# A change to a kernel

A Trainium2 kernel in raw Bass for eight cores. Each change is traced through the code before it is run; then its result is given, and at the end why.

## The inputs

From the reference program:

~~~python
kernel_name = 'mk_conv_attn_hybrid_d4_conv_nchw256_r4_e91ed0'
~~~

The reference program's inputs, by name, type and shape, before any split over the cores:

~~~text
x: float32 [4, 64, 32, 32]
L0_conv_ln1_w: float32 [2, 64]
L0_conv_ln1_b: float32 [2, 64]
L0_conv_in_proj_w: float32 [2, 256, 64]
L0_conv_conv_w: float32 [2, 128, 1, 3, 3]
L0_conv_conv_b: float32 [2, 128]
L0_conv_x_proj_w: float32 [2, 4, 36, 128]
L0_conv_dt_proj_w: float32 [2, 4, 128, 4]
L0_conv_dt_proj_b: float32 [2, 4, 128]
L0_conv_A_log: float32 [2, 512, 16]
L0_conv_Ds: float32 [2, 512]
L0_conv_out_norm_w: float32 [2, 128]
L0_conv_out_norm_b: float32 [2, 128]
L0_conv_out_proj_w: float32 [2, 64, 128]
L1_conv_w_reduce: float32 [16, 64]
L1_conv_b_reduce: float32 [16]
L1_conv_w_span: float32 [144, 16]
L1_conv_b_span: float32 [144]
L2_attn_Wh: float32 [64, 16]
L2_attn_bh: float32 [16]
L2_attn_Wl: float32 [64, 16]
L2_attn_bl: float32 [16]
L2_attn_Wg: float32 [64, 64]
L2_attn_bg: float32 [64]
L2_ffn_Wr: float32 [64, 8]
L2_ffn_br: float32 [8]
L2_ffn_ln_g: float32 [8, 64]
L2_ffn_ln_b: float32 [8, 64]
L2_ffn_W1: float32 [8, 64, 256]
L2_ffn_b1: float32 [8, 256]
L2_ffn_W2: float32 [8, 256, 64]
L2_ffn_b2: float32 [8, 64]
L3_attn_Wq: float32 [64, 32]
L3_attn_Wv: float32 [64, 32]
L3_attn_Vw: float32 [32]
L3_ffn_gate_w: float32 [16, 64]
L3_ffn_lattice_weights: float32 [16, 64, 64]
L3_ffn_out_w: float32 [64, 64]
L3_ffn_out_b: float32 [64]
L3_ffn_ln_g: float32 [64]
L3_ffn_ln_b: float32 [64]
~~~

## The kernel

This version passes the check below. Parts that the changes do not touch are left out, as marked.

~~~python
from contextlib import ExitStack
import concourse.bass as bass
from concourse import mybir
F32 = mybir.dt.float32
BF16 = mybir.dt.bfloat16
F32R = mybir.dt.float32r
ACT = mybir.ActivationFunctionType
ALU = mybir.AluOpType
AX = mybir.AxisListType
CORES, B, C, HW = 8, 4, 64, 32
SHARERS = CORES // B
L = HW * HW
HALF = L // 2
RUN = 4
MINE = HALF // SHARERS
PADW = HW + 2
LAYERS, DI, NS, KD, R = 2, 128, 16, 4, 4
DH = DI // 2
MS = NS // 2
PAIRS = KD * MS
UNITS = 2 * PAIRS
ORDER = (0, 2, 1, 3)
TAPS, PE_TAPS, ACT_TAPS = 9, 3, 3
# ... lines 24 to 27 left out
TB = L // 128
# ... lines 29 to 33 left out
SKIP_PAIRS = (8, 10)
BLOCKS = (1, 3, 2, 0)
LOADS = PAIRS
TURNED = tuple(range(0, PAIRS, 2))
def nth_unit(n):
    pair, dh = divmod(n, 2)
    t, j = divmod(pair, PAIRS)
    return t * PAIRS + j // 2 * 2 + dh + 1
# ... lines 42 to 47 stand in the diff
        out[name] = (at, rows, cols, row0)
        at += cols
    return out, at
ENTRY, ENTRY_COLS = columns([
    ("in_x", 128, DI, 0), ("in_z", 128, DI, 0), ("dt_down", R, KD * DI, 0), ("dt_up", R, KD * DI, 0),
# ... lines 53 to 75 left out
        self.sem, self.per = sem, per
    def at(self, turn=0, j=None):
        return turn * self.per + (self.per if j is None else j)
def program(nc, x, entry_w, layer_w, shared_w, pick_w, select_w, out):
    ctx = ExitStack()
    with ctx:
        def sb(name, shape, dt=F32):
            return ctx.enter_context(nc.sbuf_tensor(name, shape, dt))
        def pb(name):
            return ctx.enter_context(nc.psum_tensor(name, [128, L], F32))
        def flag(name, per=1):
            return Flag(ctx.enter_context(nc.semaphore(name)), per)
        EW = [sb(f"entry_weights_{i}", [128, ENTRY_COLS]) for i in range(LAYERS)]
        LW = [sb(f"layer_weights_{i}", [128, LAYER_COLS]) for i in range(LAYERS)]
# ... lines 90 to 96 stand in the diff
            at, rows, cols, row0 = (ENTRY if name in ENTRY else LAYER)[name]
            table = (EW if name in ENTRY else LW)[layer]
            return table[row0:row0 + rows, at + a:at + (cols if n is None else a + n)]
        def sw(name, a=0, n=None):
            at, rows, cols, row0 = SHARED[name]
            return SW[row0:row0 + rows, at + a:at + (cols if n is None else a + n)]
        xs = sb("xs", [C, L])
# ... lines 104 to 110 left out
        parts = sb("parts", [128, 2, L], F32R)
        W_dt = sb("W_dt", [DI, LAYERS, KD * DI])
        soft, delta = sb("soft", [DI, 4, L]), sb("delta", [DI, KD, L])
        lqhk = sb("lqhk", [128, 2, L])
        step_low, step_high = lqhk, delta
        du_high, du_low = soft[:, 0:2, :], soft[:, 2:4, :]
# ... lines 117 to 129 left out
        du_turned = padded[:, 1:1 + HW, 1:1 + HW]
# ... lines 131 to 141 left out
        own = slice(0, C), slice(C, 128)
# ... lines 143 to 170 left out
        P_y, P_b, P_c, P_m = pb("P_y"), pb("P_b"), pb("P_c"), pb("P_m")
# ... lines 172 to 182 left out
        def turned_part(b, q):
            at = b * 128 + q * DH
            return turned_drive[:, :, at:at + DH].rearrange("p h (r c) -> p h r c", c=HW)
        def du_block(b):
            rows = 128 // HW
            return du_turned[:, b * rows:(b + 1) * rows].rearrange("p (h r) c -> p h r c", h=2)
        def image(ap):
            return ap.rearrange("p (a b) -> p a b", b=HW)
# ... lines 191 to 219 left out
        act_tap, pool_tap = flag("act_tap", 2 * ACT_TAPS), flag("pool_tap", 2 * (ACT_TAPS - 1))
        conv_mm, u_ready, col_ready = flag("conv_mm", 2), flag("u_ready", 2), flag("col_ready")
        pick_out = flag("pick_out")
        proj_mm, part_row, part_col = flag("proj_mm", 2), flag("part_row"), flag("part_col")
# ... lines 224 to 231 stand in the diff
        du_mm, du_act, du_half = flag("du_mm", KD + 1), flag("du_act", KD), flag("du_half")
        scaled, scaled_half, drive_turned = flag("scaled", PAIRS // 2), flag("scaled_half"), flag("drive_turned", PAIRS)
        c_mm, slot_in = flag("c_mm", PAIRS // 2), [flag(f"slot_in_{i}") for i in range(3)]
# ... lines 235 to 240 stand in the diff
            t, i = divmod(load, LOADS)
            pair = t * PAIRS + (i - 1 if i % 2 else i + 1)
            return (pool_multiplied.sem, nth_pair(pair)) if i % 2 else (drive_out.sem, nth_unit(2 * pair + 1))
        y_out = flag("y_out", 3)
# ... lines 245 to 300 left out
        def _(sp):
            sp.dma_start(xs[:], x).then_inc(x_in.sem, 16)
            sp.dma_start(SW[:, 0:SCAN_COLS], shared_w[:, 0:SCAN_COLS]).then_inc(early_in.sem, 16)
            sp.dma_start(EW[0][:], entry_w[0]).then_inc(layer_in[0].sem, 16)
            sp.dma_start(LW[0][:], layer_w[0]).then_inc(layer_in[0].sem, 16)
            sp.dma_start(pick_in, pick_w).then_inc(pick_arrived.sem, 16)
            sp.dma_start(EW[1][:], entry_w[1]).then_inc(layer_in[1].sem, 16)
            sp.dma_start(LW[1][:], layer_w[1]).then_inc(layer_in[1].sem, 16)
            sp.dma_start(pick[:], select_w).then_inc(late_in.sem, 16)
            sp.dma_start(SW[:, SCAN_COLS:], shared_w[:, SCAN_COLS:]).then_inc(late_in.sem, 16)
            lower, upper = slice(0, DH), slice(DH, DI)
# ... lines 312 to 319 stand in the diff
                    if i % 16 == 0:
                        sp.wait_ge(bc_written.sem, bc_written.at(t, 16 * (i // 16 + 1)))
                    if load >= 3:
                        sp.wait_ge(*used(load - 3))
                    for q, rows in enumerate((lower, upper)):
                        row = bc_store[t, kk // 2, 2 * NS * (i % 2) + NS * (kk % 2) + q * MS + m, :]
                        sp.dma_start(slots[load % 3][rows], row.unsqueeze(0).broadcast_to([DH, L])).then_inc(
                            slot_in[load % 3].sem, 16)
                def spread_steps(kk):
                    g, i = t * KD + kk, kk % 2
                    sp.wait_ge(delta_out.sem, delta_out.at(t, kk + 2))
                    if g >= 2:
                        sp.wait_ge(exp_out.sem, (g - 1) * 2 * MS)
                    for rows in (lower, upper):
# ... lines 334 to 356 stand in the diff
                for i in range(4, LOADS):
                    load_rows(i)
                    kk = i // 8
                    if i % 8 == 7 and kk + 1 < KD:
                        spread_steps(kk + 1)
                    if i % 8 == 0:
                        spread_du(kk)
# ... lines 364 to 366 left out
            sp.wait_ge(y_ready.sem, y_ready.at())
            sp.dma_start(out, result[:]).then_inc(stored.sem, 16)
            sp.wait_ge(stored.sem, 16)
        @block.gpsimd
        def _(pool):
            nc.gpsimd.memset(zeros[:], 0.0).then_inc(cleared.sem, 1)
            nc.gpsimd.memset(padded[:], 0.0).then_inc(cleared.sem, 1)
            for t in range(LAYERS):
# ... lines 375 to 381 left out
                def delta_u(kk):
                    g = t * KD + kk
                    pool.wait_ge(delta_out.sem, delta_out.at(t, kk + 2))
                    if g >= 2:
                        pool.wait_ge(drive_out.sem, (g - 1) * MS)
                    nc.gpsimd.tensor_tensor(du_high[:, kk % 2, :], delta[:, kk, :], (u_row if kk < 2 else u_col)[:],
# ... lines 388 to 399 stand in the diff
                                                slots[load % 3], ALU.mult).then_inc(drive_out.sem, 1)
                def times_c(j):
                    pair, load = t * PAIRS + j, t * LOADS + j + 1
                    pool.wait_ge(*landed(load))
                    for dh in range(2):
# ... lines 405 to 411 stand in the diff
                        delta_u(kk + 1)
                    times_c(j)
                    if j + 3 < PAIRS:
                        drives(j + 3)
            pool.wait_ge(scaled.sem, scaled.at(LAYERS - 1))
# ... lines 417 to 441 left out
            nc.gpsimd.tensor_tensor(W1_parts[1], sw("W1"), W1_parts[0], ALU.subtract).then_inc(weights_ready.sem, 1)
            pool.wait_ge(tap_out.sem, tap_out.at())
            nc.gpsimd.memset(w_parts, 0.0).then_inc(cleared.sem, 1)
            for h, rows in enumerate(own):
                pool.wait_ge(*((x_two.sem, h) if h else (cleared.sem, WEIGHTS)))
                pool.wait_ge(x_one.sem, h + 1)
                nc.gpsimd.tensor_tensor(x_parts[own[1 - h], h, :], normed2[rows], x_parts[rows, h, :],
                                        ALU.subtract).then_inc(x_two.sem, 1)
        @block.scalar
        def _(act):
# ... lines 452 to 454 left out
            def square(cen, done, turn, P, sq, pieces, banks):
                for h, part in enumerate(pieces):
                    act.wait_ge(cen.sem, cen.at(turn, h + 1))
                    nc.scalar.activation(sq[:, part], P[:, banks[h]], ACT.Square).then_inc(done.sem, 1)
            def inverse_root(var, root, turn, eps, P, rs, pieces, banks):
                for h, part in enumerate(pieces):
                    act.wait_ge(var.sem, var.at(turn, h + 1))
                    nc.scalar.activation(rs[:, part], P[:, banks[h]], ACT.Ln, bias=sw(eps)).then_inc(root.sem, 1)
                    act.wait_ge(root.sem, root.at(turn, 2 * h + 1))
                    nc.scalar.activation(rs[:, part], rs[:, part], ACT.Exp, scale=-0.5).then_inc(root.sem, 1)
# ... lines 465 to 468 left out
            for t in range(LAYERS):
                square(ln_cen, ln_sq, t, P_b, next_sq, halves, halves)
                if t == 0:
                    act.wait_ge(pick_arrived.sem, 16)
                    nc.scalar.copy(pick_bc[:].rearrange("p a b -> p (a b)"), pick_in).then_inc(pick_out.sem, 1)
# ... lines 474 to 482 left out
                for h in range(2):
                    act.wait_ge(pad_full.sem, pad_full.at(t, h + 1))
                    for i in range(ACT_TAPS):
                        dy, dx = divmod(PE_TAPS + i, 3)
                        r0 = dy + h * HW // 2
                        nc.scalar.activation(image(scaled_taps[h * ACT_TAPS + i]),
                                             padded[:, r0:r0 + HW // 2, dx:dx + HW], ACT.Identity,
                                             scale=lw(t, "conv_w", PE_TAPS + i, 1)).then_inc(act_tap.sem, 1)
                act.wait_ge(z_mm.sem, z_mm.at(t))
                nc.scalar.activation(zgate[:], P_m[:], ACT.Silu, bias=in_bias[:, t, 1:2]).then_inc(z_gate.sem, 1)
                if t == 0:
                    act.wait_ge(layer_in[1].sem, layer_in[1].at())
                    for j, name in enumerate(("in_x", "in_z")):
                        last = nc.scalar.activation(in_w[:, 1, j * DI:(j + 1) * DI], lw(1, name), ACT.Identity,
                                                    scale=lw(1, "ln1_w"))
                    last.then_inc(in_folded[1].sem, 1)
                    act.wait_ge(prep_mm[1].sem, 1)
                    take_prepared(nc.scalar.copy, 1, P_y).then_inc(prep_out[1].sem, 1)
# ... lines 501 to 509 left out
                if t:
                    act.wait_ge(high_step.sem, high_step.at(t - 1))
                else:
                    act.wait_ge(pick_out.sem, 1)
                for h, part in enumerate(halves):
                    act.wait_ge(dt_mm.sem, dt_mm.at(t, h + 1))
                    nc.scalar.activation(delta[:, 0, part], P_m[:, part], ACT.Softplus,
                                         bias=lw(t, "dt_b", ORDER[0], 1)).then_inc(delta_out.sem, 1)
                nc.scalar.preload_act_table_set("natural_log_exp_and_others")
                def softplus_rest():
                    nc.scalar.preload_act_table_set("softplus")
                    act.wait_ge(soft_in.sem, soft_in.at(t))
                    act.wait_ge(soft_last.sem, soft_last.at(t))
                    for kk in range(1, KD):
                        nc.scalar.activation(delta[:, kk, :], delta[:, kk, :], ACT.Softplus).then_inc(delta_out.sem, 1)
                    nc.scalar.preload_act_table_set("natural_log_exp_and_others")
                act.wait_ge(proj_mm.sem, proj_mm.at(t, 1))
# ... lines 527 to 543 stand in the diff
                act.wait_ge(b_out.sem, b_out.at(t, 1))
# ... lines 545 to 557 stand in the diff
                        act.wait_ge(scanned.sem, n - 3)
                    at = (dh * KD + ORDER[kk]) * MS + m
                    kept = j % 2 == 0 or n % UNITS == UNITS - 1
                    nc.scalar.activation((kept_decays if kept else spread_decays)[dh],
                                         step_high[:, kk, :] if dh else step_low[:, kk % 2, :], ACT.Exp,
                                         scale=A_neg[:, t, at:at + 1]).then_inc(exp_out.sem, 1)
                first = t * PAIRS
                decay_of(0, 0)
# ... lines 566 to 600 stand in the diff
                        nc.scalar.activation(skips, sw("ident"), ACT.Identity,
                                             scale=D_sum[:, t:t + 1]).then_inc(skip_sum.sem, 1)
                    if j == 2 * MS:
                        act.wait_ge(summed.sem, 2 * (first + 2 * MS))
                        nc.scalar.copy(ysum[:], P_y[:]).then_inc(y_out.sem, 1)
                    if j == 2 * MS + 4 and t + 1 < LAYERS:
                        rates(t + 1)
                    if j == 3 * MS:
                        act.wait_ge(y_out.sem, y_out.at(t, 1))
                        nc.scalar.activation(bias_z[:], zgate[:], ACT.Identity, scale=lw(t, "on_b")).then_inc(bz_out.sem, 1)
# ... lines 611 to 616 left out
            def top_exp_act(f, n):
                act.wait_ge(f.diff.sem, f.diff.at(f.turn))
                nc.scalar.activation(weight[:, 0:f.blocks * n], weight[:, 0:f.blocks * n], ACT.Exp).then_inc(f.exp.sem, 1)
            def top_turn_act(f):
                for h in range(2):
                    act.wait_ge(f.tr.sem, f.tr.at(f.turn, h + 1))
                    nc.scalar.copy(wT_parts[:, f.pieces[h]], P_m[0:96, f.banks[h]]).then_inc(f.wT.sem, 1)
            def exp_act(b):
                N = pair_keys(BLOCKS[b], 0)
# ... lines 626 to 628 left out
            def turned_act(b):
                N = pair_keys(BLOCKS[b], 0)
# ... lines 631 to 633 left out
                nc.scalar.copy(probT[:, 0:N], P_c[:, 0:N]).then_inc(sc_T.sem, 1)
# ... lines 635 to 643 left out
            nc.scalar.activation(col[:, 3, 0:1], P_b[:, 0:1], ACT.Ln, bias=sw("eps5")).then_inc(group_act.sem, 1)
            act.wait_ge(group_act.sem, LOGGED)
            nc.scalar.activation(col[:, 4, 0:1], col[:, 3, 0:1], ACT.Exp, scale=-0.5).then_inc(group_act.sem, 1)
# ... lines 647 to 649 left out
            for j, (to, P, bias) in enumerate(((hk, P_b, "bh"), (lq, P_m, "bl"))):
                act.wait_ge(lh_mm.sem, j + 1)
                nc.scalar.activation(to, P[:], ACT.Identity, bias=sw(bias)).then_inc(lh_out.sem, 1)
            def exp_turned(n):
# ... lines 654 to 656 left out
                nc.scalar.copy(expd_T[:, n % 2, :], P_m[:]).then_inc(s_T.sem, 1)
            def denominators(h):
                act.wait_ge(av_mm.sem, av_mm.at(0, (h + 1) * TB // 2))
                nc.scalar.activation(rs[own[0], halves[h]], P_y[own[1], halves[h]], ACT.Ln).then_inc(den.sem, 1)
                act.wait_ge(den.sem, den.at(0, 2 * h + 1))
                nc.scalar.activation(rs[own[0], halves[h]], rs[own[0], halves[h]], ACT.Exp,
                                     scale=-1.0).then_inc(den.sem, 1)
# ... lines 664 to 677 left out
            for h, rows in enumerate(own):
                nc.scalar.copy(x_parts[rows, h, :], normed2[rows]).then_inc(x_one.sem, 1)
# ... lines 680 to 692 left out
            def value_act(i):
                act.wait_ge(pair_in.sem, V_TWO if i else V_ONE)
                nc.scalar.copy(value4[:, halves[i]], P_b[:, halves[i]]).then_inc(v4_out.sem, 1)
# ... lines 696 to 700 left out
            for b, k in enumerate(BLOCKS):
                for s in range(PAIR_STEPS):
# ... lines 703 to 717 left out
                    if g == 2:
                        act.wait_ge(pair_in.sem, V_TOKENS)
                        nc.scalar.copy(u_col[:, 0:HALF], P_c[:, 0:HALF]).then_inc(vt_out.sem, 1)
# ... lines 721 to 728 left out
            for i, rows in enumerate(own):
                for half_rows in own:
                    last = nc.scalar.copy(twice[half_rows, i * MINE:(i + 1) * MINE], normed_mine[rows])
            last.then_inc(dup_out.sem, 1)
            top_exp_act(top_lat, E3)
            top_turn_act(top_lat)
# ... lines 735 to 745 stand in the diff
                    for j, name in enumerate(("in_x", "in_z")):
                        last = nc.vector.tensor_scalar(in_w[:, t, j * DI:(j + 1) * DI], lw(t, name), lw(t, "ln1_w"),
                                                       None, ALU.mult)
                    last.then_inc(in_folded[t].sem, 1)
                for h, part in enumerate(halves):
                    dve.wait_ge(ln_rs.sem, ln_rs.at(t, 2 * h + 2))
                    nc.vector.tensor_tensor(next_nrm[:, part], P_b[:, part], next_rs[:, part], ALU.mult).then_inc(ln_out.sem, 1)
# ... lines 753 to 755 left out
                else:
                    nc.vector.tensor_copy(xs[:], P_b[0:C]).then_inc(x_out.sem, 1)
# ... lines 758 to 782 left out
                nc.vector.tensor_copy(image(u_col[:]), turned(u_row[:])).then_inc(col_ready.sem, 1)
                dve.wait_ge(rate_exp.sem, rate_exp.at(t))
                nc.vector.tensor_scalar(A_neg[:, t, :], A_exp[:, t, :], -1.0, None, ALU.mult).then_inc(rate_out.sem, 1)
                if t:
                    dve.wait_ge(drive_out.sem, drive_out.at(t - 1))
                for h, part in enumerate(halves):
                    dve.wait_ge(delta_out.sem, delta_out.at(t, h + 1))
                    nc.vector.tensor_tensor(du_high[:, 0, part], delta[:, 0, part], u_row[:, part],
                                            ALU.mult).then_inc(du_dve.sem, 1)
# ... lines 792 to 799 stand in the diff
                dve.wait_ge(du_half.sem, du_half.at(t))
                if t:
                    dve.wait_ge(drive_turned.sem, drive_turned.at(t - 1))
                for b in range(TB // 2, TB):
                    for q in range(2):
                        n = b * 2 * NS + q * MS
                        last = nc.vector.tensor_scalar(
                            turned_part(b, q), du_block(b),
                            b_turned[:, 0, n:n + 1], None, ALU.mult)
                last.then_inc(scaled_half.sem, 1)
                def scan(back, pair, dh):
                    n = 2 * pair + dh
                    dve.wait_ge(exp_out.sem, n + 1)
# ... lines 813 to 819 stand in the diff
                        decay = kept
                    nc.vector.tensor_tensor_scan(
                        place(pair, dh)[:, back], decay[:, back], drive[:, back], 0.0,
                        ALU.mult, ALU.add).then_inc(scanned.sem, 1)
                def times_c(pair, dh, part=slice(None)):
                    dve.wait_ge(scanned.sem, 2 * pair + dh + 1)
                    dve.wait_ge(c_mm.sem, nth_pair(pair))
                    to = place(pair, dh)[:, part]
                    return nc.vector.tensor_tensor(to, to, P_c[:, part], ALU.mult)
                first, end = t * PAIRS, (t + 1) * PAIRS
                for j in TURNED:
                    back = slice(None, None, -1) if ORDER[j // MS] >= 2 else slice(None)
                    for dh in range(2):
                        scan(back, first + j, dh)
                    if j == 0:
                        dve.wait_ge(dt_mm.sem, dt_mm.at(t))
                        nc.vector.tensor_scalar(delta[:, KD - 1, :], P_c[:], lw(t, "dt_b", ORDER[KD - 1], 1), None,
                                                ALU.add).then_inc(soft_last.sem, 1)
                    for dh in range(2):
                        scan(back, first + j + 1, dh)
# ... lines 840 to 847 stand in the diff
                dve.wait_ge(y_out.sem, y_out.at(t, 1))
                for h, part in enumerate(halves):
                    nc.vector.tensor_tensor(image(ysum[:, part]), image(ysum[:, part]),
                                            turned(P_y[:])[:, h * HW // 2:(h + 1) * HW // 2],
# ... lines 852 to 869 left out
            def top_choose(f, n, bias, take):
# ... lines 871 to 883 left out
                nc.vector.tensor_tensor(by_block(weight, f, n), lg, largest(0), ALU.subtract).then_inc(f.diff.sem, 1)
                chosen, equal, before = (by_block(ap, f, n) for ap in (above, equals, rank))
# ... lines 886 to 894 left out
            def top_weights(f, n):
# ... lines 896 to 911 left out
                nc.vector.tensor_tensor(w_out[2], w, bf, ALU.subtract).then_inc(f.dve.sem, 1)
            def max_dve(b):
                base, N, P = 5 * b, pair_keys(BLOCKS[b], 0), (P_y, P_b)[b % 2]
# ... lines 915 to 918 left out
                nc.vector.tensor_reduce(col[:, 0, b:b + 1], P[:, 0:N], AX.X, ALU.max).then_inc(sc_dve.sem, 1)
# ... lines 920 to 947 left out
            nc.vector.scalar_tensor_tensor(hid[own[1]], P_m[own[1], 0:HALF], 0.0, hid[own[1]], ALU.max,
                                           ALU.subtract).then_inc(group_dve.sem, 1)
# ... lines 950 to 956 left out
            for part in quarters:
                nc.vector.tensor_tensor(X[:, part], X[:, part], P_y[:, part], ALU.add).then_inc(inv_out.sem, 1)
# ... lines 959 to 961 left out
            nc.vector.scalar_tensor_tensor(hk[rows], P_b[rows], sw("bh")[rows], hk[rows], ALU.add,
                                           ALU.subtract).then_inc(lh_two.sem, 1)
            dve.wait_ge(lh_out.sem, 2)
            for i, part in enumerate(halves):
                if i:
                    nc.vector.memset(g_one[:, :, own[1]], 1.0).then_inc(g_out.sem, 1)
                    dve.wait_ge(g_mm.sem, g_mm.at())
                    nc.vector.tensor_tensor(g_one[:, :, own[0]], P_c[:, 0:TB * C].rearrange("p (t c) -> p t c", t=TB),
                                            sw("bg").unsqueeze(1).broadcast_to([128, TB, C]), ALU.add).then_inc(g_out.sem, 1)
                for rows in (slice(32, 64), slice(96, 128)):
                    nc.vector.scalar_tensor_tensor(lq[rows, part], P_m[rows, part], sw("bl")[rows], lq[rows, part],
                                                   ALU.add, ALU.subtract).then_inc(lh_two.sem, 1)
            for n in range(TB):
                dve.wait_ge(s_mm.sem, s_mm.at(0, n + 1))
                nc.vector.tensor_reduce(col[:, 0, n:n + 1], (P_b, P_c)[n % 2][:], AX.X, ALU.max).then_inc(s_max.sem, 1)
                dve.wait_ge(s_max.sem, s_max.at(0, n + 1))
                nc.vector.tensor_scalar(col[:, 1, n:n + 1], col[:, 0, n:n + 1], -1.0, None, ALU.mult).then_inc(s_neg.sem, 1)
                if n == 1:
                    dve.wait_ge(fold_mm.sem, 1)
                    nc.vector.tensor_tensor(b1g[:], P_y[:, HALF:HALF + 2 * E2], sw("b1"), ALU.add).then_inc(folded.sem, 1)
# ... lines 982 to 1025 left out
            for b, k in enumerate(BLOCKS):
                for s in range(PAIR_STEPS):
# ... lines 1028 to 1042 left out
                    if b == 1 and s == 5:
                        dve.wait_ge(lattice_mm.sem, 1)
                        nc.vector.tensor_copy(sw("lattice"), P_c[:, HALF:2 * HALF]).then_inc(lattice_out.sem, 1)
# ... lines 1046 to 1074 left out
        def _(pe):
# ... lines 1076 to 1093 left out
            for t in range(LAYERS):
                if t == 0:
# ... lines 1096 to 1098 left out
                    for part in halves:
                        half(P_b, sw("same_center"), xs, part).then_inc(ln_cen.sem, 1)
                for h, part in enumerate(halves):
                    pe.wait_ge(ln_sq.sem, ln_sq.at(t, h + 1))
                    half(P_c, sw("mean_upper"), next_sq, part).then_inc(ln_var.sem, 1)
# ... lines 1104 to 1107 left out
                for h, part in enumerate(halves):
                    pe.wait_ge(ln_out.sem, ln_out.at(t, h + 1))
                    half(P_c, in_w[:, t, 0:DI], next_nrm, part).then_inc(x_mm.sem, 1)
# ... lines 1111 to 1115 left out
                for h in range(2):
                    for tap in range(PE_TAPS):
                        dy, dx = divmod(tap, 3)
                        r0 = dy + h * HW // 2
                        last = nc.tensor.matmul(
                            P_b[:, halves[h]], lw(t, "conv", tap * DI, DI),
                            padded[:, r0:r0 + HW // 2, dx:dx + HW],
                            start=tap == 0, stop=tap == PE_TAPS - 1)
                    last.then_inc(conv_mm.sem, 1)
# ... lines 1125 to 1133 stand in the diff
                def turn_du(kk, P, blocks):
                    for b in blocks:
                        last = nc.tensor.transpose(P[:, b * 128:b * 128 + 128],
                                                   du_high[:, kk % 2, b * 128:b * 128 + 128], sw("ident"))
                    last.then_inc(du_mm.sem, 1)
                def turn_drive(pair, dh):
                    for b in range(TB):
                        last = nc.tensor.transpose((P_m, P_b)[dh][:, b * 128:b * 128 + 128],
                                                   turned_drive[:, dh, b * 128:b * 128 + 128], sw("ident"))
                    last.then_inc(drive_turned.sem, 1)
                if t == 0:
                    prepare(1, P_y)
                keep_warm(1, P_y if t else P_c)
                pe.wait_ge(z_gate.sem, z_gate.at(t))
                for h, part in enumerate(halves):
# ... lines 1149 to 1155 stand in the diff
                for h in range(2):
                    pe.wait_ge(du_dve.sem, du_dve.at(t, h + 1))
                    turn_du(0, P_y, range(h * TB // 2, (h + 1) * TB // 2))
                pe.wait_ge(b_out.sem, b_out.at(t, 1))
                time_steps(1)
                pe.wait_ge(pick_out.sem, 1)
                def spread_c(pair):
# ... lines 1163 to 1172 stand in the diff
                    nc.tensor.matmul(P_y[0:DH, halves[1]], zeros[:], SW[:, 0:HALF], start=False, stop=False)
                def add_skipped(h):
                    pe.wait_ge(skip_sum.sem, skip_sum.at(t))
# ... lines 1176 to 1192 stand in the diff
                pe.wait_ge(du_act.sem, du_act.at(t, 1))
                pe.wait_ge(du_half.sem, du_half.at(t))
                time_steps(2)
                pe.wait_ge(soft_in.sem, soft_in.at(t, 1))
                time_steps(3)
# ... lines 1198 to 1234 stand in the diff
                    pe.wait_ge(x_out.sem, t)
# ... lines 1236 to 1241 stand in the diff
                pe.wait_ge(multiplied.sem, nth_unit(2 * end - 1))
                add_up(end - 1, 1)
                for h, part in enumerate(halves):
                    pe.wait_ge(y_out.sem, y_out.at(t, h + 2))
                    half(P_m, sw("center128"), ysum[:], part).then_inc(on_cen.sem, 1)
                for h, part in enumerate(halves):
                    pe.wait_ge(on_sq.sem, on_sq.at(t, h + 1))
                    half(P_c, sw("mean128"), sq, part).then_inc(on_var.sem, 1)
# ... lines 1250 to 1252 left out
            def norm_pe(f, src, ready, first, step=1, turn=0, warm=0, bank=P_y):
                keep_warm(warm, bank)
                for h, part in enumerate(f.pieces):
                    pe.wait_ge(ready.sem, ready.at(turn, first + h * step))
# ... lines 1257 to 1284 left out
            nc.tensor.matmul(P_b[:, 0:1], sw("group"), col[:, 2, 0:1], start=True, stop=True).then_inc(group_mm.sem, 1)
# ... lines 1286 to 1326 left out
            def scores(n):
# ... lines 1328 to 1333 left out
                product((P_b, P_c)[n % 2], lq[:, n * 128:n * 128 + 128], hk).then_inc(s_mm.sem, 1)
# ... lines 1335 to 1406 left out
            def keys(i):
                nc.tensor.matmul(P_b[:, halves[i]], sw("Wv", i * 128, 128), normed, start=True, stop=True).then_inc(pair_in.sem, 1)
# ... lines 1409 to 1438 left out
            for b, k in enumerate(BLOCKS):
                P = (P_y, P_b)[b % 2]
# ... lines 1441 to 1495 left out
        at, rows, n, row0 = table[name]
# ... lines 1497 to 1524 left out
    rows = lambda a: np.broadcast_to(np.reshape(a, (1, -1)), (128, np.size(a)))
# ... lines 1526 to 1563 left out
def kernel(**inputs):
# ... lines 1565 to 1595 left out
    parts = np.stack([r.results[core]["out"] for core in range(CORES)])
    parts = parts.reshape(B, SHARERS, 2, C, MINE // RUN, RUN).transpose(0, 3, 2, 4, 1, 5)
    return np.ascontiguousarray(parts).reshape(B, C, HW, HW)
~~~

## The check

Each version is built for the chip and then run in the instruction-level simulator with its race detector on. The run must end, and the outputs must be finite and agree with the reference within bounds. A version can fail by a data race, a semaphore race, a deadlock, NaN or inf, wrong values, a read of memory that it has not written, or a refusal by the build. The simulator fills memory that was never written with NaN and refuses most reads of bytes that still belong to an earlier tile.

## Change 1, to the kernel above

~~~diff
--- before.py
+++ after.py
@@ -42,6 +42,9 @@
 def nth_pair(pair):
     t, j = divmod(pair, PAIRS)
     return t * (PAIRS // 2) + j // 2 + 1
+def sums_to(pair):
+    t, j = divmod(pair, PAIRS)
+    return t * UNITS + (2 * j if j % 2 and j + 1 < PAIRS else min(2 * j + 4, UNITS))
 def columns(spec):
     at, out = 0, {}
     for name, rows, cols, row0 in spec:
@@ -90,7 +93,7 @@
         SW = sb("shared_weights", [128, SHARED_COLS])
         pick = sb("pick", [3 * 32, E3, 128], BF16)
         pick_bc = sb("pick_bc", [128, 2 * MS, 128], F32R)
-        bc_rows = sb("bc_rows", [128, L])
+        bc_rows = sb("bc_rows", [C, L])
         bc_store = nc.dram_tensor("bc_store", (LAYERS, 2, 4 * NS, L), F32, kind="Internal").ap()
         b_turned = sb("b_turned", [128, 2, TB * 2 * NS])
         def lw(layer, name, a=0, n=None):
@@ -224,8 +227,10 @@
         dt_mm, soft_in, soft_last = flag("dt_mm", KD + 1), flag("soft_in", KD - 2), flag("soft_last")
         part_two = flag("part_two", 2)
         bc_copied, bc_written = flag("bc_copied", 2), flag("bc_written", 32)
-        low_step, low_du = flag("low_step", KD * 32), flag("low_du", KD * 32)
-        high_step, high_du = flag("high_step", KD * 16), flag("high_du", KD * 16)
+        low_step, low_du = flag("low_step", (KD - 1) * 32), flag("low_du", (KD - 1) * 32)
+        high_step, high_du = flag("high_step", (KD - 1) * 16), flag("high_du", (KD - 1) * 16)
+        first_spread = flag("first_spread", 4)
+        LOW_STEP, HIGH_STEP, LOW_DU, HIGH_DU = range(1, 5)
         delta_out = flag("delta_out", KD + 1)
         du_dve, du_pool = flag("du_dve", 2), flag("du_pool", KD - 1)
         b_mm, b_out = flag("b_mm", 2), flag("b_out", 2)
@@ -235,6 +240,12 @@
         pool_multiplied = flag("pool_multiplied", PAIRS // 2)
         exp_out, scanned, summed = (flag(n, UNITS) for n in ("exp_out", "scanned", "summed"))
         multiplied, drive_out = flag("multiplied", PAIRS), flag("drive_out", PAIRS)
+        def spread(t, kk, dh, of_du=False):
+            if kk == 0:
+                low, high = (LOW_DU, HIGH_DU) if of_du else (LOW_STEP, HIGH_STEP)
+                return first_spread.sem, first_spread.at(t, high if dh else low)
+            low, high = (low_du, high_du) if of_du else (low_step, high_step)
+            return (high.sem, high.at(t, kk * 16)) if dh else (low.sem, low.at(t, kk * 32))
         def landed(load):
             return slot_in[load % 3].sem, 32 * (load // 3 + 1)
         def used(load):
@@ -312,8 +323,7 @@
             for t in range(LAYERS):
                 def store_rows(c):
                     sp.wait_ge(bc_copied.sem, bc_copied.at(t, c + 1))
-                    rows = lower if c else upper
-                    sp.dma_start(bc_store[t, c], bc_rows[rows]).then_inc(bc_written.sem, 16)
+                    sp.dma_start(bc_store[t, c], bc_rows[:]).then_inc(bc_written.sem, 16)
                 def load_rows(i):
                     load, j = t * LOADS + i, i - 1 if i % 2 else i + 1
                     kk, m = divmod(j, MS)
@@ -334,23 +344,19 @@
                         sp.dma_start(step_low[rows, i, :], delta[lower, kk, :]).then_inc(low_step.sem, 16)
                 def spread_du(kk):
                     g, i = t * KD + kk, kk % 2
-                    sp.wait_ge(*((du_pool.sem, du_pool.at(t, kk)) if kk else (du_dve.sem, du_dve.at(t))))
+                    sp.wait_ge(du_pool.sem, du_pool.at(t, kk))
                     if g >= 2:
                         sp.wait_ge(drive_out.sem, (g - 1) * MS)
                     for rows in (lower, upper):
                         sp.dma_start(du_low[rows, i, :], du_high[lower, i, :]).then_inc(low_du.sem, 16)
                 def upper_steps(kk):
-                    sp.wait_ge(low_step.sem, low_step.at(t, (kk + 1) * 32))
+                    sp.wait_ge(*spread(t, kk, 0))
                     sp.dma_start(step_high[lower, kk, :], delta[upper, kk, :]).then_inc(high_step.sem, 16)
                 def upper_du(kk):
-                    sp.wait_ge(low_du.sem, low_du.at(t, (kk + 1) * 32))
+                    sp.wait_ge(*spread(t, kk, 0, of_du=True))
                     sp.wait_ge(du_mm.sem, du_mm.at(t, kk + 2))
                     sp.dma_start(du_high[lower, kk % 2, :], du_high[upper, kk % 2, :]).then_inc(high_du.sem, 16)
-                spread_steps(0)
-                spread_du(0)
                 store_rows(0)
-                upper_steps(0)
-                upper_du(0)
                 for i in range(4):
                     load_rows(i)
                 store_rows(1)
@@ -388,12 +394,12 @@
                                             ALU.mult).then_inc(du_pool.sem, 1)
                 def drives(j):
                     pair, kk = t * PAIRS + j, j // MS
-                    g, load = t * KD + kk, t * LOADS + j - 1
+                    load = t * LOADS + j - 1
                     pool.wait_ge(*landed(load))
                     for dh in range(2):
                         n = 2 * pair + dh
                         if j % MS == 1:
-                            pool.wait_ge(*((high_du.sem, (g + 1) * 16) if dh else (low_du.sem, (g + 1) * 32)))
+                            pool.wait_ge(*spread(t, kk, dh, of_du=True))
                         if pair >= 2:
                             pool.wait_ge(scanned.sem, n - 3)
                         nc.gpsimd.tensor_tensor(drives_of[dh], (du_high if dh else du_low)[:, kk % 2, :],
@@ -405,7 +411,35 @@
                         pool.wait_ge(scanned.sem, 2 * pair + dh + 1)
                         last = nc.gpsimd.tensor_tensor(place(pair, dh), place(pair, dh), slots[load % 3], ALU.mult)
                     last.then_inc(pool_multiplied.sem, 1)
+                def second_part(c):
+                    rows = slice(32, 64)
+                    pool.wait_ge((part_row, part_col)[c].sem, t + 1)
+                    pool.wait_ge(bc_copied.sem, bc_copied.at(t, c + 1))
+                    nc.gpsimd.tensor_tensor(parts[rows, c, :], bc_rows[rows], parts[rows, c, :],
+                                            ALU.subtract).then_inc(part_two.sem, 1)
+                lower, upper = own
+                pool.wait_ge(delta_out.sem, delta_out.at(t, 2))
+                if t:
+                    pool.wait_ge(exp_out.sem, exp_out.at(t - 1))
+                for rows in own:
+                    last = nc.gpsimd.tensor_copy(step_low[rows, 0, :], delta[lower, 0, :])
+                last.then_inc(first_spread.sem, 1)
+                pool.wait_ge(first_spread.sem, first_spread.at(t, LOW_STEP))
+                pool.wait_ge(du_dve.sem, du_dve.at(t))
+                nc.gpsimd.tensor_copy(step_high[lower, 0, :], delta[upper, 0, :]).then_inc(first_spread.sem, 1)
+                for rows in own:
+                    last = nc.gpsimd.tensor_copy(du_low[rows, 0, :], du_high[lower, 0, :])
+                last.then_inc(first_spread.sem, 1)
+                pool.wait_ge(first_spread.sem, first_spread.at(t, LOW_DU))
+                pool.wait_ge(du_mm.sem, du_mm.at(t, 2))
+                nc.gpsimd.tensor_copy(du_high[lower, 0, :], du_high[upper, 0, :]).then_inc(first_spread.sem, 1)
+                pool.wait_ge(first_spread.sem, first_spread.at(t, HIGH_DU))
+                second_part(0)
+                pool.wait_ge(part_two.sem, part_two.at(t, 1))
                 drives(1)
+                pool.wait_ge(drive_out.sem, drive_out.at(t, 2))
+                second_part(1)
+                pool.wait_ge(part_two.sem, part_two.at(t))
                 for j in TURNED:
                     kk, m = divmod(j, MS)
                     if m == MS // 2 and kk + 1 < KD:
@@ -527,17 +561,15 @@
                 nc.scalar.copy(parts[0:64, 0, :], P_b[0:64]).then_inc(part_row.sem, 1)
                 def take_b(c):
                     act.wait_ge(b_mm.sem, b_mm.at(t, c + 1))
-                    nc.scalar.copy(b_turned[:, c, :], P_c[:, 0:TB * 2 * NS]).then_inc(b_out.sem, 1)
-                def scale_du(pair, blocks):
-                    j = pair - t * PAIRS
-                    kk, m = divmod(j, MS)
-                    for b in blocks:
-                        for q in range(2):
-                            n = b * 2 * NS + NS * (kk % 2) + q * MS + m
-                            last = nc.scalar.activation(
-                                turned_part(b, q), du_block(b),
-                                ACT.Identity, scale=b_turned[:, kk // 2, n:n + 1])
-                    last.then_inc(scaled.sem, 1)
+                    nc.scalar.copy(b_turned[:, c, :], (P_y if c else P_c)[:, 0:TB * 2 * NS]).then_inc(b_out.sem, 1)
+                def scale_du(pair, a, z):
+                    kk, m = divmod(pair - t * PAIRS, MS)
+                    for i in range(a, z):
+                        b, q = divmod(i, 2)
+                        n = b * 2 * NS + NS * (kk % 2) + q * MS + m
+                        last = nc.scalar.activation(turned_part(b, q), du_block(b), ACT.Identity,
+                                                    scale=b_turned[:, kk // 2, n:n + 1])
+                    return last
                 take_b(0)
                 act.wait_ge(du_mm.sem, du_mm.at(t, 1))
                 nc.scalar.copy(du_turned[:, 0:HW // 2], image(P_y[:, halves[0]])).then_inc(du_act.sem, 1)
@@ -545,13 +577,13 @@
                 act.wait_ge(du_act.sem, du_act.at(t, 1))
                 if t:
                     act.wait_ge(drive_turned.sem, drive_turned.at(t - 1))
-                scale_du(t * PAIRS, range(TB // 2))
+                scale_du(t * PAIRS, 0, TB).then_inc(scaled.sem, 1)
                 act.wait_ge(rate_out.sem, rate_out.at(t))
                 def decay_of(j, dh):
                     kk, m = divmod(j, MS)
-                    g, n = t * KD + kk, 2 * (t * PAIRS + j) + dh
+                    n = 2 * (t * PAIRS + j) + dh
                     if m == 0:
-                        act.wait_ge(*((high_step.sem, (g + 1) * 16) if dh else (low_step.sem, (g + 1) * 32)))
+                        act.wait_ge(*spread(t, kk, dh))
                     if j % 2:
                         act.wait_ge(scanned.sem, n - 1)
                     elif n >= 4:
@@ -566,35 +598,40 @@
                 decay_of(0, 1)
                 for j in TURNED:
                     kk, m = divmod(j, MS)
-                    def next_drive():
-                        if m == MS - 2:
-                            act.wait_ge(du_mm.sem, du_mm.at(t, kk + 3))
-                            nc.scalar.copy(du_turned, image(P_c[:])).then_inc(du_act.sem, 1)
-                            act.wait_ge(du_act.sem, du_act.at(t, kk + 2))
+                    more, turns = j + 2 < PAIRS, m == MS - 2
+                    ahead = more and not turns and j not in (0, 4)
+                    if ahead:
                         act.wait_ge(drive_turned.sem, nth_unit(2 * (first + j) + 1))
-                        scale_du(first + j + 2, range(TB))
-                    if j and j + 2 < PAIRS:
-                        next_drive()
+                        scale_du(first + j + 2, 0, 6)
                     if j == 0:
                         take_step(1)
                     decay_of(j + 1, 0)
                     if j == 0:
                         take_step(2)
+                    if ahead:
+                        scale_du(first + j + 2, 6, 10)
+                    if more and turns:
+                        act.wait_ge(du_mm.sem, du_mm.at(t, kk + 3))
+                        nc.scalar.copy(du_turned, image(P_c[:])).then_inc(du_act.sem, 1)
                     decay_of(j + 1, 1)
                     if j == 0:
-                        next_drive()
-                    if j + 2 < PAIRS:
+                        act.wait_ge(proj_mm.sem, proj_mm.at(t))
+                        nc.scalar.copy(parts[0:64, 1, :], P_y[0:64]).then_inc(part_col.sem, 1)
+                        act.wait_ge(bc_written.sem, bc_written.at(t, 16))
+                        act.wait_ge(part_two.sem, part_two.at(t, 1))
+                        nc.scalar.copy(bc_rows[:], P_y[64:128]).then_inc(bc_copied.sem, 1)
+                    if more:
+                        if turns:
+                            act.wait_ge(du_act.sem, du_act.at(t, kk + 2))
+                        if not ahead:
+                            act.wait_ge(drive_turned.sem, nth_unit(2 * (first + j) + 1))
+                        scale_du(first + j + 2, 10 if ahead else 0, 2 * TB).then_inc(scaled.sem, 1)
                         decay_of(j + 2, 0)
                         decay_of(j + 2, 1)
                     if j == 0:
-                        act.wait_ge(proj_mm.sem, proj_mm.at(t))
-                        nc.scalar.copy(parts[0:64, 1, :], P_y[0:64]).then_inc(part_col.sem, 1)
-                        if t:
-                            act.wait_ge(bc_written.sem, bc_written.at(t - 1))
-                        nc.scalar.copy(bc_rows[0:64], P_y[64:128]).then_inc(bc_copied.sem, 1)
+                        take_b(1)
                     if j == 2:
                         softplus_rest()
-                        take_b(1)
                     if j == 4:
                         act.wait_ge(late_in.sem, late_in.at())
                         act.wait_ge(skip_sum.sem, skip_sum.at(t, 1))
@@ -735,11 +772,6 @@
             norm_act(n_last, "eps5")
         @block.vector
         def _(dve):
-            def second_part(t, c):
-                rows = slice(32, 64)
-                dve.wait_ge((part_row, part_col)[c].sem, t + 1)
-                nc.vector.tensor_tensor(parts[rows, c, :], (P_b, P_y)[c][rows], parts[rows, c, :],
-                                        ALU.subtract).then_inc(part_two.sem, 1)
             for t in range(LAYERS):
                 if t == 0:
                     dve.wait_ge(layer_in[t].sem, layer_in[t].at())
@@ -792,8 +824,8 @@
                 dve.wait_ge(proj_mm.sem, proj_mm.at(t, 1))
                 if t:
                     dve.wait_ge(bc_written.sem, bc_written.at(t - 1))
-                nc.vector.tensor_copy(bc_rows[64:128], P_b[64:128]).then_inc(bc_copied.sem, 1)
-                second_part(t, 0)
+                    dve.wait_ge(part_two.sem, part_two.at(t - 1))
+                nc.vector.tensor_copy(bc_rows[:], P_b[64:128]).then_inc(bc_copied.sem, 1)
                 dve.wait_ge(du_mm.sem, du_mm.at(t, 2))
                 nc.vector.tensor_copy(du_turned[:, HW // 2:], image(P_y[:, halves[1]])).then_inc(du_half.sem, 1)
                 dve.wait_ge(b_out.sem, b_out.at(t, 1))
@@ -813,7 +845,7 @@
                     dve.wait_ge((drive_out if pair % 2 else drive_turned).sem, nth_unit(n))
                     before = pair - (2 if pair % 2 else 4)
                     if before >= 0:
-                        dve.wait_ge(summed.sem, 2 * before + 2)
+                        dve.wait_ge(summed.sem, sums_to(before))
                     kept, spread = kept_decays[dh], spread_decays[dh]
                     decay, drive = (kept, spread) if pair % 2 == 0 else (spread, drives_of[dh])
                     if n % UNITS == UNITS - 1:
@@ -840,8 +872,6 @@
                     times_c(first + j + 1, 0).then_inc(multiplied.sem, 1)
                     if j + 2 < PAIRS:
                         times_c(first + j + 1, 1).then_inc(multiplied.sem, 1)
-                    if j == 0:
-                        second_part(t, 1)
                 for part, done in zip(halves, (last_half, multiplied)):
                     times_c(end - 1, 1, part).then_inc(done.sem, 1)
                 dve.wait_ge(summed.sem, summed.at(t))
@@ -1125,9 +1155,9 @@
                 def time_steps(kk):
                     product((P_y, P_c)[kk % 2], W_dt[:, t, ORDER[kk] * DI:(ORDER[kk] + 1) * DI],
                             (u_row if kk < 2 else u_col)[:]).then_inc(dt_mm.sem, 1)
-                def project_turned(c):
+                def project_turned(c, P):
                     for b in range(TB):
-                        last = nc.tensor.matmul(P_c[:, b * 2 * NS:(b + 1) * 2 * NS],
+                        last = nc.tensor.matmul(P[:, b * 2 * NS:(b + 1) * 2 * NS],
                                                 (u_col if c else u_row)[:, b * 128:b * 128 + 128],
                                                 lw(t, "xproj", c * 128 + 64, 2 * NS), start=True, stop=True)
                     last.then_inc(b_mm.sem, 1)
@@ -1149,7 +1179,7 @@
                     pe.wait_ge(u_ready.sem, u_ready.at(t, h + 1))
                     half(P_m, W_dt[:, t, ORDER[0] * DI:(ORDER[0] + 1) * DI], u_row[:], part).then_inc(dt_mm.sem, 1)
                 product(P_b, lw(t, "xproj", 0, 128), u_row[:]).then_inc(proj_mm.sem, 1)
-                project_turned(0)
+                project_turned(0, P_c)
                 if t == 0:
                     pe.wait_ge(prep_out[1].sem, 1)
                     pe.wait_ge(late_in.sem, late_in.at())
@@ -1163,10 +1193,10 @@
                     kk, m = divmod(pair - t * PAIRS, MS)
                     product(P_c, pick_bc[0:64, MS * (kk % 2) + m, :], parts[0:64, kk // 2, :]).then_inc(c_mm.sem, 1)
                 def add_up(pair, h):
-                    kk, m = divmod(pair - t * PAIRS, MS)
+                    j = pair - t * PAIRS
                     for dh in range(2):
                         last = half(P_y[dh * DH:dh * DH + DH], sw("fold"), place(pair, dh), halves[h],
-                                    start=m == 0 and kk in (0, 2), stop=m == MS - 1 and kk in (1, 3))
+                                    start=j in (1, 2 * MS + 1), stop=j in (2 * MS - 2, PAIRS - 1))
                         if h:
                             last.then_inc(summed.sem, 1)
                 def hold_pace():
@@ -1176,17 +1206,12 @@
                     half(P_y, skips, u_row[:], halves[h], start=False, stop=False)
                 def join(weights, src, part, start=False, stop=False):
                     return half(P_b, weights, src, part, start, stop)
-                def keep_pace(j):
-                    if j in SKIP_PAIRS:
-                        add_skipped(SKIP_PAIRS.index(j))
-                    elif j + 1 != 2 * MS and j + 2 < PAIRS:
-                        hold_pace()
                 first, end = t * PAIRS, (t + 1) * PAIRS
                 pe.wait_ge(scaled.sem, nth_pair(first))
                 pe.wait_ge(scaled_half.sem, scaled_half.at(t))
                 pe.wait_ge(delta_out.sem, delta_out.at(t, 2))
                 turn_drive(first, 0)
-                pe.wait_ge(part_two.sem, part_two.at(t, 1))
+                pe.wait_ge(part_row.sem, part_row.at(t))
                 pe.wait_ge(bc_copied.sem, bc_copied.at(t, 1))
                 turn_drive(first, 1)
                 pe.wait_ge(col_ready.sem, col_ready.at(t))
@@ -1198,37 +1223,44 @@
                 pe.wait_ge(soft_in.sem, soft_in.at(t, 2))
                 product(P_y, lw(t, "xproj", 128, 128), u_col[:]).then_inc(proj_mm.sem, 1)
                 pe.wait_ge(soft_last.sem, soft_last.at(t))
+                pe.wait_ge(part_two.sem, part_two.at(t, 1))
                 spread_c(first + 1)
+                pe.wait_ge(part_col.sem, part_col.at(t))
+                pe.wait_ge(bc_copied.sem, bc_copied.at(t))
+                project_turned(1, P_y)
                 for j in TURNED:
                     pair, (kk, m) = first + j, divmod(j, MS)
-                    if j + 2 < PAIRS:
-                        pe.wait_ge(scaled.sem, nth_pair(pair + 2))
-                        for dh in range(2):
-                            pe.wait_ge(scanned.sem, 2 * pair + dh + 3)
-                            turn_drive(pair + 2, dh)
+                    if j + 2 == PAIRS:
+                        break
+                    pe.wait_ge(scaled.sem, nth_pair(pair + 2))
+                    for dh in range(2):
+                        pe.wait_ge(scanned.sem, 2 * pair + dh + 3)
+                        turn_drive(pair + 2, dh)
+                        if dh == 0 and j not in (0, 2 * MS):
+                            hold_pace()
                     if j == 0:
-                        pe.wait_ge(part_two.sem, part_two.at(t))
-                        pe.wait_ge(bc_copied.sem, bc_copied.at(t))
+                        pe.wait_ge(b_out.sem, b_out.at(t))
                     if j == 2 * MS:
                         pe.wait_ge(y_out.sem, y_out.at(t, 1))
-                    pe.wait_ge(pool_multiplied.sem, nth_pair(pair))
-                    add_up(pair, 0)
-                    add_up(pair, 1)
-                    keep_pace(j)
-                    if j + 2 == PAIRS:
-                        break
                     pe.wait_ge(multiplied.sem, nth_unit(2 * pair + 3))
-                    add_up(pair + 1, 0)
-                    add_up(pair + 1, 1)
-                    keep_pace(j + 1)
-                    if m == MS // 2 and kk + 1 < KD:
+                    turns = m == MS // 2 and kk + 1 < KD
+                    if turns:
                         pe.wait_ge(du_pool.sem, du_pool.at(t, kk + 1))
                         turn_du(kk + 1, P_c, range(TB))
+                    for h in range(2):
+                        add_up(pair + 1, h)
+                    pe.wait_ge(pool_multiplied.sem, nth_pair(pair))
+                    for h in range(2):
+                        add_up(pair, h)
+                    if turns:
                         pe.wait_ge(du_act.sem, du_act.at(t, kk + 2))
-                    if j == 2:
-                        project_turned(1)
-                        pe.wait_ge(b_out.sem, b_out.at(t))
+                    if j + 2 == 2 * MS:
+                        pe.wait_ge(part_two.sem, part_two.at(t))
                     spread_c(pair + 3)
+                    if j in SKIP_PAIRS:
+                        add_skipped(SKIP_PAIRS.index(j))
+                    elif j + 2 != 2 * MS:
+                        hold_pace()
                 pe.wait_ge(scanned.sem, 2 * end - 2)
                 pe.wait_ge(bz_out.sem, bz_out.at(t))
                 if t:
@@ -1236,6 +1268,9 @@
                 for part in halves:
                     join(sw("same_center"), xs, part, start=True)
                     join(join_w[:, t, :], bias_z, part)
+                pe.wait_ge(pool_multiplied.sem, nth_pair(end - 2))
+                for h in range(2):
+                    add_up(end - 2, h)
                 pe.wait_ge(last_half.sem, t + 1)
                 pe.wait_ge(multiplied.sem, nth_unit(2 * end - 2))
                 add_up(end - 1, 0)
~~~

### Trace

1. Hunks in order.
- `sums_to`: new wait value for `summed`.
- `bc_rows` becomes `[C, L]`.
- `low_*`/`high_*` flags lose their kk=0 share; new `first_spread` (4 per layer); helper `spread`.
- SP: kk=0 spreads removed; both stores read all of `bc_rows`.
- Pool: kk=0 spreads as copies, plus both `second_part`s.
- ACT: `scale_du` in slices, `take_b(1)` moved and read from P_y, second `bc_rows` copy gated.
- DVE: `second_part` gone, `bc_rows` copy to partitions 0-63, `sums_to` wait.
- PE: `project_turned(1, P_y)`, odd pair added before even, start/stop and pacing moved, last even pair after the join.

2. Constants: MS=8, PAIRS=32, UNITS=64, TB=8. `nth_unit` gives 32t + 2(j//2) + dh + 1; `nth_pair` gives 16t + j//2 + 1.

3. Does kk=0 spreading on Pool overwrite live bytes? `step_low[rows, 0, :]` waits `exp_out.at(t - 1)`, 64 at t=1, so every decay read is over. `step_high` is `delta`, so the next copy overwrites `delta[lower, 0]`. It waits LOW_STEP (both low copies read) and `du_dve.at(t)` (DVE's product read it). HIGH_STEP=2 follows. `du_low[.,0]` at t=1 was last read by Pool's kk=2 drives. DVE waits `drive_out.at(t - 1)` before `du_dve`, so that read is ordered. `du_high[lower, 0]` waits LOW_DU=3 and `du_mm.at(t, 2)`, the two PE turns of kk=0. Consumers wait 1 to 4 through `spread`, and all increments come from Pool.

4. Reduced counts: kk=1 waits `low_step.at(t, 32)`, kk=3 waits 96 = (KD-1)*32; high gives 16 and 48. The SP loop from i=4 reaches `spread_steps(1)` at i=7 and `spread_du(1)` at i=8, so none asks for kk=0. The `upper_*` calls are in left-out lines. ACT's `high_step.at(t - 1)` is 48; Pool's kk=0 reads of `delta` are ordered before ACT's next write, because ACT waited HIGH_STEP.

5. Is the residual still of the right rows? It was P[32:64] minus its rounding; now it is `bc_rows[32:64]`, which is P[96:128]. `bc_store` puts B in rows 0-31 and C in 32-63 (`2 * NS * (i % 2)`, odd i serving `times_c`). `pick_bc[0:64]` multiplies `parts[0:64]`, C as a rounded part plus remainder, so both ranges should hold C. The weight packing is left out; the printed indexing agrees.

6. Reuse of `bc_rows`: DVE writes, then SP's store and Pool's `second_part(0)` read. ACT's rewrite waits `bc_written.at(t, 16)` and `part_two.at(t, 1)`. DVE at t=1 waits `bc_written.at(0)`=32 and `part_two.at(0)`=2. Both reads are covered on each rewrite. For `bc_copied`, ACT's increment cannot precede the waits for the first: SP and Pool are behind those two semaphores, and PE waits for 1 before the second `proj_mm`, which ACT needs.

7. P_b without DVE's residual read: `turn_drive(first, 1)` waits `part_row` and `bc_copied.at(t, 1)`, its two readers. P_y: the second projection is read by ACT only; `project_turned(1, P_y)` waits `part_col` and `bc_copied.at(t)`, and `take_b(1)` reads it before `b_out.at(t)`, which PE awaits before the first `add_up`. The Trainium skill's PSUM page calls for guarding two engines by bank and quadrant, and these waits do so.

8. P_c: `spread_c(first + 1)` comes after `soft_last` and `part_two.at(t, 1)`. In a turn iteration (j=4), `turn_du(1, P_c)` follows `multiplied` for pair 5, the last reader; `spread_c(7)` waits `du_act.at(t, 2)`. At j=14 `spread_c(17)` is the first to read part 1 and waits `part_two.at(t)`=2t+2.

9. Startup deadlock? ACT: `decay_of(0, *)` needs Pool copies 1 and 2, which need `delta_out` and `du_dve`. ACT then does `take_step(1)`, decays of pair 1 (scanned 1, 2) and the second projection. Pool reaches `drives(1)` after `second_part(0)`, needing `part_row`, `bc_copied` 1 and load 0. Its `second_part(1)` needs ACT after scans 0 and 1, whose drives come from PE. PE waits `part_col`, which ACT gives without `scaled` for pair 2. SP's load 3 needs `drive_out`=2, given by `drives(1)`. No cycle.

10. `summed` order is pair 1, 0, 3, 2, ... with two increments each. `sums_to(1)`=2, `sums_to(0)`=4, `sums_to(3)`=6, `sums_to(2)`=8, `sums_to(28)`=60; pairs 30 and 31 both give 64. Counts after each add: 2, 4, 6, 8, 60, then 62 and 64. The next-layer uses of 30 and 31 wait for 64, which is safe.

11. Middle deadlock at j=4: PE holds at `du_act.at(t, 2)`. ACT reaches the copy in j=6 after `decay_of(7, 0)`, needing scanned 13. That scan needs `drive_turned` for pair 6, issued at the top of PE's j=4, and `summed` 8 from j=2. `turn_du` was also issued first. It closes. At j=8 ACT is `ahead` and waits for pair 8's turn: PE j=6 needs scan 15, hence drives(7) from Pool's j=4 and `sums_to(5)`=10 from PE's j=4. That closes too.

12. Accumulation: start at pairs 1 and 17, each first of its group; stop at 14 (after 15) and 31 (after 30). Is `hold_pace` ever outside an open group? The in-turn one skips j=0 and j=16; the closing one skips j=14. ACT's `ysum` copy waits `summed` 32, complete after j=14, and PE waits `y_out` before `add_up(17)`. No PE write lands on P_y in between.

13. `scale_du` slices: 0-6, 6-10, 10-16 or 0-16 cover 2*TB=16; the first is 0-8 with DVE doing the other blocks. `scaled` gets 1+15=16 per layer. The ahead slice waits for PE's read of `turned_drive`, and `du_turned` is replaced only at m=6, before the new kk's slices and after all the old ones; DVE's half read was passed through `scaled_half`.

14. Tail: the loop breaks at j=30 with pairs 0-29 added. The join into P_b waits scanned 2*end-2, covering unit 61, the last user of P_b, since unit 63 takes `kept`. `add_up(30)` waits `pool_multiplied`=16(t+1), then pair 31.

15. Legality: Pool touches only SBUF. Copies shift partitions 0-63 to 64-127 and back; the kernel already has such a Pool shift in `x_parts[own[1 - h]]`. In `drives(1)`, Pool reads after Pool writes wait on `first_spread`, as the skill's GPSIMD page requires between cores. In `scan`, the local `spread` hides the helper, but `scan` never calls it.

16. Weighing: no fault found. The riskiest access is the in-place kk=0 copy over `delta[lower, 0]`, closed by the LOW_STEP and `du_dve` waits; next is the P_y reuse, closed by `part_col`, `bc_copied.at(t)` and `b_out.at(t)`. Left-out uses of `bc_rows` and the weight packing remain unknown. The forecast is a pass.

Verdict before the run: it passes the check (chance of passing: 82 in 100).

### Result

The version passed the check. It also gave the right result on a Trainium2 chip.

## Why change 1 passed

A near version failed with a data race:

~~~text
RaceCondition: Single-core race (core 0)
WRITE(delta) without proper synchronization with prior op READ(delta) which is Pool instruction #13, but this WRITE is only synchronized with Pool instructions through #11.
Prior Instruction I-357 :  PL TensorCopy out=[dt.float32@lqhk_set+131072:[[2048, 64], [1, 1024]]] in=[dt.float32@delta_set:[[4096, 64], [1, 1024]]]  update:S[first_spread]++1
Current Instruction I-359 :  PL TensorCopy wait:S[du_dve]>=2 out=[dt.float32@delta_set:[[4096, 64], [1, 1024]]] in=[dt.float32@delta_set+262144:[[4096, 64], [1, 1024]]]  update:S[first_spread]++1
~~~

From that version to this one:

~~~diff
--- before.py
+++ after.py
@@ -425,4 +425,5 @@
                     last = nc.gpsimd.tensor_copy(step_low[rows, 0, :], delta[lower, 0, :])
                 last.then_inc(first_spread.sem, 1)
+                pool.wait_ge(first_spread.sem, first_spread.at(t, LOW_STEP))
                 pool.wait_ge(du_dve.sem, du_dve.at(t))
                 nc.gpsimd.tensor_copy(step_high[lower, 0, :], delta[upper, 0, :]).then_inc(first_spread.sem, 1)
@@ -430,9 +431,14 @@
                     last = nc.gpsimd.tensor_copy(du_low[rows, 0, :], du_high[lower, 0, :])
                 last.then_inc(first_spread.sem, 1)
+                pool.wait_ge(first_spread.sem, first_spread.at(t, LOW_DU))
                 pool.wait_ge(du_mm.sem, du_mm.at(t, 2))
                 nc.gpsimd.tensor_copy(du_high[lower, 0, :], du_high[upper, 0, :]).then_inc(first_spread.sem, 1)
+                pool.wait_ge(first_spread.sem, first_spread.at(t, HIGH_DU))
                 second_part(0)
+                pool.wait_ge(part_two.sem, part_two.at(t, 1))
                 drives(1)
+                pool.wait_ge(drive_out.sem, drive_out.at(t, 2))
                 second_part(1)
+                pool.wait_ge(part_two.sem, part_two.at(t))
                 for j in TURNED:
                     kk, m = divmod(j, MS)
~~~

The easiest place to break is the in-place copy on Pool, `step_high[lower, 0, :]` from `delta[upper, 0, :]`. Because `step_low, step_high = lqhk, delta`, it overwrites `delta[lower, 0]`, which the two preceding Pool copies into `step_low` read. `pool.wait_ge(first_spread.sem, first_spread.at(t, LOW_STEP))` orders it: the second of those copies makes the increment. `du_dve.at(t)` orders DVE's product, which reads the same rows.

The near version lacked the LOW_STEP wait. Its message names the pair: I-357 reads `delta` from partition 0 and raises `first_spread`. I-359 waits only for `du_dve` at 2 and writes the same 64 partitions, synchronised with Pool only through #11, while the read is #13. The deciding rule comes from that message: Pool program order alone does not order the overwrite after the read. The skill's GPSIMD page says consecutive Pool instructions are no barrier between cores; its spelled-out case is a read after a write.

The later copy over `du_high[lower, 0]` has the same shape, and `first_spread.at(t, LOW_DU)` orders it. That it would have been reported next is likely, not run. Other in-diff reuses hold too: `bc_rows` by `bc_written` and `part_two`, P_y by `part_col`, `bc_copied.at(t)` and `b_out.at(t)`, and the new add order by `sums_to`.

The trace in hindsight. The forecast was right. Step 3 decided it, closing the copy over `delta[lower, 0]` with LOW_STEP and `du_dve`; the near run confirms that the LOW_STEP wait is needed. Step 13 is false in "`du_turned` is replaced only at m=6": each layer's start also rewrites its halves, through ACT's `du_turned[:, 0:HW // 2]` and DVE's `du_turned[:, HW // 2:]`. The conclusion survives. The pass settles the doubt of steps 5 and 16 about weight packing: the residual of `bc_rows[32:64]` gives correct values. Step 14 rested on the left-out placement of `spread_decays`, and step 4 left the `upper_*` calls unseen; the run passed with both.

To carry over. When DMA spreads become back-to-back Pool copies that overwrite their own source rows, check that each overwriting copy waits for the increment of the last Pool copy that read those rows, as well as for readers on other engines.
